# A change to a kernel

A Trainium2 kernel in Tile for eight cores. Each change is traced through the code before it is run; then its result is given, and at the end why.

## The inputs

From the reference program:

~~~python
kernel_name = 'mk_adj_preln_d2_adj_r2_c40eba'
_drawn_inputs = setup_float32
def setup_float32(seed: int=0):
    np.random.seed(seed)
    _w = jnp.asarray
    def _rec_inputs():
        import jax
        import jax.numpy as jnp
        _gk = jax.random.key(0)
        x = -0.0002037 + 1 * jax.random.normal(jax.random.fold_in(_gk, 1), (5000, 128), jnp.float32)
        _a = jax.random.bernoulli(jax.random.fold_in(_gk, 2), 0.0032, (5000, 5000))
        _af = _a.astype(jnp.float32)
        adj = _af
        return (x, adj)
    x, adj = _rec_inputs()
    def _L0_gnn_setup():
        import jax, jax.numpy as jnp
        import numpy as np
        N = 5000
        F = 128
        C = 16
        AL = 0.1
        EPS = 1e-12
        key = jax.random.key(0)
        k1, k2, k3, k4 = jax.random.split(key, 4)
        A = (jax.random.uniform(k1, (N, N)) > 0.99).astype(jnp.float32)
        x = jax.random.normal(k2, (N, F), dtype=jnp.float32)
        h0 = jax.random.normal(k3, (N, F), dtype=jnp.float32)
        labels = jax.random.randint(k4, (N,), 0, C)
        y = jax.nn.one_hot(labels, C, dtype=jnp.float32)
        return {'input': x, 'A': A, 'h0': h0, 'y': y}
    _L0_gnn_all = _L0_gnn_setup()
    _L0_gnn_in = {k: v for k, v in _L0_gnn_all.items() if k in ('h0', 'y')}
    del _L0_gnn_all
    def _L1_gnn_setup():
        import jax, jax.numpy as jnp
        import numpy as np
        N = 4096
        D = 128
        ALPHA = 0.2
        NEG_INF = -9000000000000000.0
        key = jax.random.key(0)
        k1, k2, k3, k4, k5, k6 = jax.random.split(key, 6)
        inputs = jax.random.normal(k1, (N, D), dtype=jnp.float32)
        adj = (jax.random.uniform(k2, (N, N)) < 32.0 / N).astype(jnp.float32)
        adj = jnp.maximum(adj, jnp.eye(N, dtype=jnp.float32))
        cmt_weight = jax.random.uniform(k3, (N, 1), dtype=jnp.float32)
        W = jax.random.normal(k4, (D, D), dtype=jnp.float32) * (1.0 / np.sqrt(D))
        a1 = jax.random.normal(k5, (D, 1), dtype=jnp.float32) * 0.1
        a2 = jax.random.normal(k6, (D, 1), dtype=jnp.float32) * 0.1
        return {'inputs': inputs, 'adj': adj, 'cmt_weight': cmt_weight, 'W': W, 'a1': a1, 'a2': a2}
    _L1_gnn_all = _L1_gnn_setup()
    _L1_gnn_in = {k: v for k, v in _L1_gnn_all.items() if k in ('cmt_weight', 'W', 'a1', 'a2')}
    del _L1_gnn_all
    return {'x': x, 'adj': adj, 'L0_gnn_h0': _L0_gnn_in['h0'], 'L0_gnn_y': _L0_gnn_in['y'], 'L1_gnn_cmt_weight': _L1_gnn_in['cmt_weight'], 'L1_gnn_W': _L1_gnn_in['W'], 'L1_gnn_a1': _L1_gnn_in['a1'], 'L1_gnn_a2': _L1_gnn_in['a2']}
def setup_float32(seed=0):
    import zlib
    import numpy as np
    out = dict(_drawn_inputs(seed))
    spreads = {}
    factors = {'L1_gnn_a1': 3.676}
    for name, (base, spread) in spreads.items():
        noise = np.random.default_rng([zlib.crc32(name.encode()), seed]).standard_normal(out[name].shape)
        drawn = base * np.exp(spread * noise) if base else spread * noise
        out[name] = jnp.asarray(drawn.astype(out[name].dtype))
    for name, factor in factors.items():
        out[name] = (out[name] * factor).astype(out[name].dtype)
    return out
def setup_inputs():
    return {k: jnp.asarray(v).astype(jnp.bfloat16) for k, v in setup_float32(0).items()}
~~~

## The kernel

This version passes the check below.

~~~python
import concourse.bass as bass
from concourse import mybir
from concourse.masks import make_identity
AF = mybir.ActivationFunctionType
ALU = mybir.AluOpType
BF = mybir.dt.bfloat16
F32 = mybir.dt.float32
U16 = mybir.dt.uint16
ET = mybir.EngineType
N, D, C = 5000, 128, 16
NT, NB, P = 40, 5, 128
NR = 8
TAIL = N - P
DUP = NT * P - N
PW = 136
HW_ = PW // 2
F0 = 40.0
EPS = 1e-5
TINY = 1e-30
E1 = 3
def input_shard_spec():
    return {}
def kernel(tc, ins, outs):
    nc = tc.nc
    V, S, G, T = nc.vector, nc.scalar, nc.gpsimd, nc.tensor
    x, adj, h0, y = ins["x"], ins["adj"], ins["L0_gnn_h0"], ins["L0_gnn_y"]
    W, a1, a2 = ins["L1_gnn_W"], ins["L1_gnn_a1"], ins["L1_gnn_a2"]
    out = outs[0]
    pid = nc.partition_id()
    base4 = nc.s_assert_within(pid * 640 + 4 * P - (pid // 7) * DUP, 0, TAIL,
                               skip_runtime_bounds_check_because="4480 + 512 - 120 is the largest value, at pid 7")
    def row0(b):
        return pid * 640 + b * P if b < 4 else base4
    with (
        tc.sbuf_pool(name="cst", bufs=1) as cst,
        tc.sbuf_pool(name="big", bufs=1) as big,
        tc.sbuf_pool(name="rot", bufs=2) as rot,
        tc.sbuf_pool(name="sml", bufs=2) as sml,
        tc.tile_pool(name="drm", bufs=1, space=bass.MemoryType.DRAM) as drm,
        tc.psum_pool(name="pst", bufs=2) as pst,
    ):
        xs = big.tile([P, NT, D], BF, name="xs")
        at = big.tile([P, NB, NT, P], BF, name="at")
        h = big.tile([P, NT, D], BF, name="h")
        attn = cst.tile([P, NB, P], BF, name="attn")
        yt = cst.tile([P, NT, 32], BF, name="yt")
        wn = cst.tile([P, D], BF, name="wn")
        av = cst.tile([P, 2], BF, name="av")
        h0s = cst.tile([P, NB, D], BF, name="h0s")
        V.memset(yt[:], 0.0)
        S.preload_act_table_set("natural_log_exp_and_others")
        XG = ((0, 10), (10, 25), (25, NT))
        for lo, hi in XG:
            hi = min(hi, NT - 1)
            nc.sync.dma_start(out=xs[:, lo:hi, :], in_=x[lo * P:hi * P, :].rearrange("(t p) f -> p t f", p=P))
        nc.scalar.dma_start(out=yt[:, 0:NT - 1, 0:C], in_=y[0:(NT - 1) * P, :].rearrange("(t p) c -> p t c", p=P))
        nc.scalar.dma_start(out=yt[:, NT - 1, 0:C], in_=y[TAIL:N, :])
        nc.scalar.dma_start(out=xs[:, NT - 1, :], in_=x[TAIL:N, :])
        G.dma_start(out=wn[:], in_=W[:, :])
        G.dma_start(out=av[:, 0:1], in_=a2[:, :])
        G.dma_start(out=av[:, 1:2], in_=a1[:, :])
        for b in range(NB):
            cuts = (0, NT - 1) if b < NB - 1 else (0, 32, NT - 1)
            for lo, hi in zip(cuts, cuts[1:]):
                nc.sync.dma_start_transpose(out=at[:, b, lo:hi, :], in_=adj[bass.ds(row0(b), P), lo * P:hi * P])
            if b == 0:
                nc.sync.dma_start(out=attn[:, 0:4, :], in_=adj[bass.ds(row0(0), 4 * P), TAIL:N].rearrange("(b p) f -> p b f", p=P))
                nc.sync.dma_start(out=attn[:, 4, :], in_=adj[bass.ds(row0(4), P), TAIL:N])
                nc.sync.dma_start(out=h0s[:, 0:4, :], in_=h0[bass.ds(row0(0), 4 * P), :].rearrange("(b p) f -> p b f", p=P))
                nc.sync.dma_start(out=h0s[:, 4, :], in_=h0[bass.ds(row0(4), P), :])
        ident = cst.tile([P, P], BF, name="ident")
        make_identity(nc, ident[:])
        idtiny = cst.tile([P, P], BF, name="idtiny")
        V.tensor_scalar(out=idtiny[:], in0=ident[:], scalar1=TINY, scalar2=None, op0=ALU.mult)
        onesb = cst.tile([P, P], BF, name="onesb")
        V.memset(onesb[:], 1.0)
        epst = cst.tile([P, 1], F32, name="epst")
        V.memset(epst[:], EPS)
        val = cst.tile([P, NT], BF, name="val")
        V.memset(val[:], 1.0)
        V.memset(val[0:DUP, NT - 1:NT], 0.0)
        vown = cst.tile([P, NB], F32, name="vown")
        V.tensor_copy(out=vown[:], in_=val[:, bass.ds(pid * NB, NB)])
        y4 = cst.tile([P, 10, P], BF, name="y4")
        own4 = cst.tile([P, NB, P], BF, name="own4")
        wcat = cst.tile([P, D + 2], BF, name="wcat")
        xh = cst.tile([P, NB, D], F32, name="xh")
        x1 = cst.tile([P, NB, D], F32, name="x1")
        x1p = cst.tile([P, NB, D], F32, name="x1p")
        x1d = drm.tile([NB * P, D], F32, name="x1d")
        payf = [cst.tile([P, n, HW_], F32, name=f"payf{k}") for k, n in enumerate((E1, NB - E1))]
        every = [big.tile([P, NR, n, HW_], F32, name=f"every{k}") for k, n in enumerate((E1, NB - E1))]
        for t in payf:
            V.memset(t[:], 0.0)
        rrow = cst.tile([P, NB, P], BF, name="rrow")
        fin = [cst.tile([P, n, D], BF, name=f"fin{k}") for k, n in enumerate((3, 2))]
        gath = [big.tile([P, NR, n, D], BF, name=f"gath{k}") for k, n in enumerate((3, 2))]
        with tc.psum_pool(name="psA", bufs=1) as psA, tc.psum_pool(name="psS", bufs=1) as psS:
            yown = cst.tile([P, NB, 4, 32], BF, name="yown")
            V.tensor_copy(out=yown[:], in_=yt[:, bass.ds(pid * NB, NB), None, :].to_broadcast([P, NB, 4, 32]))
            for q0, q1 in ((0, 8), (8, 10)):
                tp = pst.tile([P, 8, P], BF, name="tp")
                for q in range(q0, q1):
                    T.transpose(tp[:, q - q0, :], yt[:, 4 * q:4 * q + 4, :].rearrange("p a c -> p (a c)"), ident[:])
                V.tensor_copy(out=y4[:, q0:q1, :], in_=tp[:, 0:q1 - q0, :])
            tp = pst.tile([P, 8, P], BF, name="tp")
            for b in range(NB):
                T.transpose(tp[:, b, :], yown[:, b, :, :].rearrange("p a c -> p (a c)"), ident[:])
            V.tensor_copy(out=own4[:], in_=tp[:, 0:NB, :])
            tp = pst.tile([P, 8, P], BF, name="tp")
            T.transpose(tp[:, 0, :], wn[:], ident[:])
            wt = cst.tile([P, P], BF, name="wt")
            V.tensor_copy(out=wt[:], in_=tp[:, 0, :])
            tpf = pst.tile([P, 2], F32, name="tp")
            T.matmul(tpf[:], lhsT=wt[:], rhs=av[:], start=True, stop=True)
            V.tensor_copy(out=wcat[:, 0:D], in_=wn[:])
            V.tensor_copy(out=wcat[:, D:D + 2], in_=tpf[:])
            tp = pst.tile([P, 8, P], BF, name="tp")
            for b in range(NB):
                T.transpose(tp[:, b, :], attn[:, b, :], ident[:])
            V.tensor_copy(out=at[:, :, NT - 1, :], in_=tp[:, 0:NB, :])
            def ln_stats(lo, n):
                st = sml.tile([P, 15, 6], F32, name="st")
                for t in range(n):
                    V.bn_stats(out=st[:, t, :], in_=xs[:, lo + t, :])
                mv = sml.tile([P, 15, 4], F32, name="mv")
                s, d, m2, _ = (mv[:, 0:n, k] for k in range(4))
                V.tensor_tensor(out=d, in0=st[:, 0:n, 1], in1=st[:, 0:n, 4], op=ALU.subtract)
                V.tensor_tensor(out=m2, in0=st[:, 0:n, 2], in1=st[:, 0:n, 5], op=ALU.add)
                V.tensor_tensor(out=s, in0=st[:, 0:n, 1], in1=st[:, 0:n, 4], op=ALU.add)
                V.tensor_tensor(out=d, in0=d, in1=d, op=ALU.mult)
                V.scalar_tensor_tensor(out=m2, in0=d, scalar=32.0, in1=m2, op0=ALU.mult, op1=ALU.add)
                rs = sml.tile([P, 15], F32, name="rs")
                S.activation(out=rs[:, 0:n], in_=m2, func=AF.Ln, scale=1.0 / D, bias=epst[:])
                S.activation(out=rs[:, 0:n], in_=rs[:, 0:n], func=AF.Exp, scale=-0.5)
                nmr = sml.tile([P, 15], F32, name="nmr")
                V.scalar_tensor_tensor(out=nmr[:, 0:n], in0=s, scalar=-0.5, in1=rs[:, 0:n], op0=ALU.mult, op1=ALU.mult)
                return rs, nmr
            def ln_apply(lo, n, rs, nmr):
                kp, kv = n * 3 // 5, n * 4 // 5
                for t in range(n):
                    if t < kv:
                        (G if t < kp else V).tensor_scalar(
                            out=h[:, lo + t, :], in0=xs[:, lo + t, :], scalar1=rs[:, t:t + 1],
                            scalar2=nmr[:, t:t + 1], op0=ALU.mult, op1=ALU.add)
                    else:
                        S.activation(out=h[:, lo + t, :], in_=xs[:, lo + t, :], func=AF.Relu,
                                     scale=rs[:, t:t + 1], bias=nmr[:, t:t + 1])
            def ln_relu(lo, n):
                kv = n * 4 // 5
                V.tensor_scalar(out=h[:, lo:lo + kv, :], in0=h[:, lo:lo + kv, :], scalar1=0.0, scalar2=None, op0=ALU.max)
            THIRDS = ((0, 4, 11), (4, 8, 27), (8, 10, 36))
            tiles = {}
            def scores(b, t):
                q0, q1, _ = THIRDS[t]
                ss = rot.tile([P, 16, P], BF, name="ss", bufs=5)
                ab = rot.tile([P, 16, P], BF, name="ab", bufs=4)
                tiles[b, t] = ss, ab
                sp = [psS.tile([P, 4, P], F32, name=f"sp{g}") for g in range(4)]
                for q in range(q0, q1):
                    for g in range(4):
                        T.matmul(sp[g][:, q - q0, :], lhsT=y4[32 * g:32 * g + 32, q, :],
                                 rhs=own4[32 * g:32 * g + 32, b, :], start=True, stop=True,
                                 tile_position=(32 * g, 0))
                for g in range(4):
                    S.activation(out=ss[:, g:4 * (q1 - q0):4, :], in_=sp[g][:, 0:q1 - q0, :], func=AF.Copy)
            def mult(b, t):
                q0, q1, p0 = THIRDS[t]
                ss, ab = tiles[b, t]
                n, k = 4 * (q1 - q0), p0 - 4 * q0
                G.tensor_tensor(out=ss[:, k:n, :], in0=ss[:, k:n, :], in1=at[:, b, p0:4 * q1, :], op=ALU.mult)
                V.tensor_tensor(out=ss[:, 0:k, :], in0=ss[:, 0:k, :], in1=at[:, b, 4 * q0:p0, :], op=ALU.mult)
            def absol(b, t, part):
                q0, q1, p0 = THIRDS[t]
                ss, ab = tiles[b, t]
                n, k = 4 * (q1 - q0), p0 - 4 * q0
                lo, hi = ((0, k), (k, n))[part]
                V.tensor_scalar(out=ab[:, lo:hi, :].bitcast(U16), in0=ss[:, lo:hi, :].bitcast(U16),
                                scalar1=0x7FFF, scalar2=None, op0=ALU.bitwise_and)
            def prod(b, t):
                q0, q1, _ = THIRDS[t]
                ss, ab = tiles[b, t]
                if t == 0:
                    tiles[b] = psA.tile([P, D], F32, name="acc"), psA.tile([P, 1], F32, name="rsum")
                for j in range(4 * q0, 4 * q1):
                    T.matmul(tiles[b][0][:], lhsT=ss[:, j - 4 * q0, :], rhs=h[:, j, :], start=(j == 0), stop=(j == NT - 1))
            def rowsum(b, t):
                q0, q1, _ = THIRDS[t]
                ss, ab = tiles[b, t]
                for j in range(4 * q0, 4 * q1):
                    T.matmul(tiles[b][1][:], lhsT=ab[:, j - 4 * q0, :], rhs=val[:, j:j + 1], start=(j == 0), stop=(j == NT - 1))
            def chain(b):
                acc, rsum = tiles[b]
                ri = sml.tile([P, 1], F32, name="ri")
                st = sml.tile([P, 6], F32, name="st2")
                mv = sml.tile([P, 2], F32, name="mv2")
                rs = sml.tile([P, 1], F32, name="rs2")
                nmr = sml.tile([P, 1], F32, name="nmr2")
                h2 = sml.tile([P, D], BF, name="h2")
                h2t = sml.tile([P, P], BF, name="h2t")
                f1 = sml.tile([P, 1], F32, name="f1")
                dg = sml.tile([P, P], BF, name="dg")
                pk, bb = (0, b) if b < E1 else (1, b - E1)
                pay = payf[pk][:].bitcast(BF)
                pf = payf[pk][:, bb, D // 2 + 1:D // 2 + 4]
                held = {}
                def s0():
                    V.tensor_scalar(out=ri[:], in0=rsum[:], scalar1=1e-12, scalar2=1.0 / 0.9, op0=ALU.max, op1=ALU.mult)
                def s1():
                    V.reciprocal(out=ri[:], in_=ri[:])
                def s2():
                    V.scalar_tensor_tensor(out=x1[:, b, :], in0=acc[:], scalar=ri[:], in1=xh[:, b, :],
                                           op0=ALU.mult, op1=ALU.add)
                    nc.sync.dma_start(out=x1d[b * P:(b + 1) * P, :], in_=x1[:, b, :])
                def s3():
                    V.bn_stats(out=st[:], in_=x1[:, b, :])
                def s4():
                    V.bn_aggr(out=mv[:], in_=st[:])
                    S.activation(out=rs[:], in_=mv[:, 1:2], func=AF.Ln, bias=epst[:])
                    S.activation(out=rs[:], in_=rs[:], func=AF.Exp, scale=-0.5)
                def s5():
                    V.scalar_tensor_tensor(out=nmr[:], in0=mv[:, 0:1], scalar=-1.0, in1=rs[:], op0=ALU.mult, op1=ALU.mult)
                    S.activation(out=h2[:], in_=x1[:, b, :], func=AF.Relu, scale=rs[:], bias=nmr[:])
                def s6():
                    tp = pst.tile([P, P], BF, name="tp")
                    T.transpose(tp[:], h2[:], ident[:])
                    V.tensor_copy(out=h2t[:], in_=tp[:])
                def s7():
                    wp = held["wp"] = pst.tile([P, D + 2], F32, name="tp")
                    T.matmul(wp[:], lhsT=h2t[:], rhs=wcat[:], start=True, stop=True)
                    V.tensor_scalar(out=f1[:], in0=wp[:, D + 1:D + 2], scalar1=F0, scalar2=-F0, op0=ALU.min, op1=ALU.max)
                    S.activation(out=f1[:], in_=f1[:], func=AF.Exp, scale=0.8)
                    S.activation(out=pf[:, 1:2], in_=wp[:, D:D + 1], func=AF.Exp)
                    S.activation(out=pf[:, 2:3], in_=wp[:, D:D + 1], func=AF.Exp, scale=0.2)
                    V.tensor_scalar(out=pay[:, bb, 0:D], in0=wp[:, 0:D], scalar1=vown[:, b:b + 1], scalar2=None, op0=ALU.mult)
                    V.tensor_copy(out=pf[:, 0:1], in_=wp[:, D:D + 1])
                    G.tensor_copy(out=pay[:, bb, D:D + 1], in_=vown[:, b:b + 1])
                def s8():
                    V.tensor_scalar(out=dg[:], in0=ident[:], scalar1=f1[:], scalar2=None, op0=ALU.mult)
                def s9():
                    rp = pst.tile([P, P], F32, name="tp")
                    T.matmul(rp[:], lhsT=onesb[:], rhs=dg[:], start=True, stop=True)
                    S.activation(out=rrow[:, b, :], in_=rp[:], func=AF.Copy)
                return [s0, s1, s2, s3, s4, s5, s6, s7, s8, s9]
            pending = []
            def step(n=1):
                for _ in range(n):
                    if pending:
                        pending.pop(0)()
            with tc.manual_schedule(engines={ET.PE, ET.Activation, ET.DVE, ET.Pool}):
                for k, (lo, hi) in enumerate(XG):
                    n = hi - lo
                    rs, nmr = ln_stats(lo, n)
                    scores(0, k)
                    ln_apply(lo, n, rs, nmr)
                    if k:
                        ln_relu(XG[k - 1][0], XG[k - 1][1] - XG[k - 1][0])
                ln_relu(XG[2][0], XG[2][1] - XG[2][0])
                V.memset(h[0:DUP, NT - 1, :], 0.0)
                V.scalar_tensor_tensor(out=xh[:], in0=h0s[:], scalar=0.1, in1=xs[:, bass.ds(pid * NB, NB), :],
                                       op0=ALU.mult, op1=ALU.add)
                order = [(b, t) for b in range(NB) for t in range(3)]
                for i in range(len(order) + 2):
                    if 3 <= i < len(order):
                        scores(*order[i])
                    if i < len(order):
                        mult(*order[i])
                        step()
                        absol(*order[i], 0)
                        step()
                    if 1 <= i < len(order) + 1:
                        absol(*order[i - 1], 1)
                        step()
                    if i >= 2:
                        prod(*order[i - 2])
                        rowsum(*order[i - 2])
                        if order[i - 2][1] == 2:
                            step(len(pending))
                            pending = chain(order[i - 2][0])
                step(len(pending))
            nc.sync.dma_start(out=x1p[:], in_=x1d[:].rearrange("(p b) f -> p b f", b=NB))
        with (
            tc.psum_pool(name="ps2", bufs=1, reuse_waits="tile") as ps2,
            tc.collective(replica_groups=[list(range(8))],
                          shared_outs=[t[:] for t in every + gath], sems=4) as cc,
        ):
            for k in range(2):
                cc.remote_dma_broadcast_einops(every[k][:], payf[k][:], remote_sem=cc.sems[k], repeat="R p b f -> S p R b f")
            for k in range(2):
                cc.wait_inc(cc.sems[k], 16, acquire=[every[k][:]])
            for b in range(NB):
                V.tensor_scalar(out=at[:, b, :, :], in0=at[:, b, :, :], scalar1=0.0, scalar2=None, op0=ALU.is_gt)
            accs = ps2.tile([P, NB, 512], F32, name="accs")
            uu = ps2.tile([P, D + 1], F32, name="uu")
            seen = 0
            atr = at[:].rearrange("p b (r c) i -> p b r c i", r=NR)
            for k, n in enumerate((E1, NB - E1)):
                ev = every[k][:].bitcast(BF)
                sc = every[k][:, :, :, D // 2 + 2:D // 2 + 4]
                for r in range(NR):
                    xw = rot.tile([P, 3, NB * P], BF, name="xw")
                    ww = rot.tile([P, 3, NB * P], BF, name="ww")
                    xv, wv = (t[:].rearrange("p t (b i) -> p b t i", b=NB) for t in (xw, ww))
                    for t in range(n):
                        V.tensor_scalar(out=xw[:, t, :], in0=rrow[:].rearrange("p b i -> p (b i)"), scalar1=sc[:, r, t, 0:1],
                                        scalar2=sc[:, r, t, 1:2], op0=ALU.mult, op1=ALU.max)
                    np_ = 1 if (k == 0 or r % 2 == 1) else 0
                    cb = k * E1
                    V.tensor_tensor(out=wv[:, :, 0:n - np_, :], in0=xv[:, :, 0:n - np_, :],
                                    in1=atr[:, :, r, cb:cb + n - np_, :], op=ALU.mult)
                    if np_:
                        G.tensor_tensor(out=wv[:, :, n - 1, :], in0=xv[:, :, n - 1, :], in1=atr[:, :, r, cb + n - 1, :], op=ALU.mult)
                    for t in range(n):
                        last = seen == NT - 1
                        T.matmul(uu[:], lhsT=onesb[:], rhs=ev[:, r, t, 0:D + 1], start=(seen == 0), stop=last)
                        for b in range(NB):
                            T.matmul(accs[:, b, 0:D + 1], lhsT=ww[:, t, b::NB], rhs=ev[:, r, t, 0:D + 1],
                                     start=(seen == 0), stop=False)
                        seen += 1
            us = cst.tile([P, D + 1], BF, name="us")
            V.tensor_copy(out=us[:], in_=uu[:])
            rd = cst.tile([P, NB], F32, name="rd")
            for b in range(NB):
                T.matmul(accs[:, b, 0:D + 1], lhsT=idtiny[:], rhs=us[:], start=False, stop=True)
            for k, (b0, b1) in enumerate(((0, 3), (3, 5))):
                V.reciprocal(out=rd[:, b0:b1], in_=accs[:, b0:b1, D])
                nu = sml.tile([P, 3, D], F32, name="nu")
                for b in range(b0, b1):
                    S.activation(out=nu[:, b - b0, :], in_=accs[:, b, 0:D], func=AF.Relu, scale=rd[:, b:b + 1])
                V.tensor_tensor(out=fin[k][:], in0=nu[:, 0:b1 - b0, :], in1=x1p[:, b0:b1, :], op=ALU.add)
                cc.remote_dma_broadcast_einops(gath[k][:], fin[k][:], remote_sem=cc.sems[2 + k], repeat="R p b f -> S p R b f")
            for k, (b0, b1) in enumerate(((0, 3), (3, 5))):
                cc.wait_inc(cc.sems[2 + k], 16, acquire=[gath[k][:]])
                nb = b1 - b0
                eng = (nc.sync, nc.scalar)[k]
                eng.dma_start(out=out[0:7 * 640, :].rearrange("(r p b) f -> p r b f", r=7, b=NB)[:, :, b0:b1, :],
                              in_=gath[k][:, 0:7, :, :])
                eng.dma_start(out=out[4480:4990, :].rearrange("(p b) f -> p b f", b=NB)[:, b0:b1, :],
                              in_=gath[k][0:102, 7, :, :])
                if k == 0:
                    eng.dma_start(out=out[4990:4992, :][None], in_=gath[k][102:103, 7, 0:2, :])
                    eng.dma_start(out=out[4992:4993, :][None], in_=gath[k][126:127, 7, 2:3, :])
                else:
                    eng.dma_start(out=out[4993:4995, :][None], in_=gath[k][126:127, 7, 0:2, :])
                eng.dma_start(out=out[4995:5000, :][None][:, b0:b1, :], in_=gath[k][127:128, 7, :, :])
~~~

## The check

Each version is built for the chip and then run in the instruction-level simulator with its race detector on. The run must end, and the outputs must be finite and agree with the reference within bounds. A version can fail by a data race, a semaphore race, a deadlock, NaN or inf, wrong values, a read of memory that it has not written, or a refusal by the build. The simulator fills memory that was never written with NaN and refuses most reads of bytes that still belong to an earlier tile. Tile gives a tile its slot at its first write; tiles of one tag take their slots in the order in which the code first writes them, while other ready work may be reordered; a deadlock over slots is found when the kernel is built.

## Change 1, to the kernel above

~~~diff
--- before.py
+++ after.py
@@ -17,7 +17,7 @@
 F0 = 40.0
 EPS = 1e-5
 TINY = 1e-30
-E1 = 3
+E1 = 2
 def input_shard_spec():
     return {}
 def kernel(tc, ins, outs):
@@ -37,7 +37,7 @@
         tc.sbuf_pool(name="rot", bufs=2) as rot,
         tc.sbuf_pool(name="sml", bufs=2) as sml,
         tc.tile_pool(name="drm", bufs=1, space=bass.MemoryType.DRAM) as drm,
-        tc.psum_pool(name="pst", bufs=2) as pst,
+        tc.psum_pool(name="pst", bufs=1) as pst,
     ):
         xs = big.tile([P, NT, D], BF, name="xs")
         at = big.tile([P, NB, NT, P], BF, name="at")
@@ -151,7 +151,8 @@
                 V.tensor_scalar(out=h[:, lo:lo + kv, :], in0=h[:, lo:lo + kv, :], scalar1=0.0, scalar2=None, op0=ALU.max)
             THIRDS = ((0, 4, 11), (4, 8, 27), (8, 10, 36))
             tiles = {}
-            def scores(b, t):
+            rsums = psA.tile([P, 8], F32, name="rsums")
+            def scores(b, t, mid=lambda: None):
                 q0, q1, _ = THIRDS[t]
                 ss = rot.tile([P, 16, P], BF, name="ss", bufs=5)
                 ab = rot.tile([P, 16, P], BF, name="ab", bufs=4)
@@ -164,6 +165,8 @@
                                  tile_position=(32 * g, 0))
                 for g in range(4):
                     S.activation(out=ss[:, g:4 * (q1 - q0):4, :], in_=sp[g][:, 0:q1 - q0, :], func=AF.Copy)
+                    if g == 1:
+                        mid()
             def mult(b, t):
                 q0, q1, p0 = THIRDS[t]
                 ss, ab = tiles[b, t]
@@ -181,14 +184,14 @@
                 q0, q1, _ = THIRDS[t]
                 ss, ab = tiles[b, t]
                 if t == 0:
-                    tiles[b] = psA.tile([P, D], F32, name="acc"), psA.tile([P, 1], F32, name="rsum")
+                    tiles[b] = psA.tile([P, D], F32, name="acc", bufs=2), rsums[:, b:b + 1]
                 for j in range(4 * q0, 4 * q1):
                     T.matmul(tiles[b][0][:], lhsT=ss[:, j - 4 * q0, :], rhs=h[:, j, :], start=(j == 0), stop=(j == NT - 1))
             def rowsum(b, t):
                 q0, q1, _ = THIRDS[t]
                 ss, ab = tiles[b, t]
                 for j in range(4 * q0, 4 * q1):
-                    T.matmul(tiles[b][1][:], lhsT=ab[:, j - 4 * q0, :], rhs=val[:, j:j + 1], start=(j == 0), stop=(j == NT - 1))
+                    T.matmul(tiles[b][1], lhsT=ab[:, j - 4 * q0, :], rhs=val[:, j:j + 1], start=(j == 0), stop=(j == NT - 1))
             def chain(b):
                 acc, rsum = tiles[b]
                 ri = sml.tile([P, 1], F32, name="ri")
@@ -205,7 +208,7 @@
                 pf = payf[pk][:, bb, D // 2 + 1:D // 2 + 4]
                 held = {}
                 def s0():
-                    V.tensor_scalar(out=ri[:], in0=rsum[:], scalar1=1e-12, scalar2=1.0 / 0.9, op0=ALU.max, op1=ALU.mult)
+                    V.tensor_scalar(out=ri[:], in0=rsum, scalar1=1e-12, scalar2=1.0 / 0.9, op0=ALU.max, op1=ALU.mult)
                 def s1():
                     V.reciprocal(out=ri[:], in_=ri[:])
                 def s2():
@@ -216,37 +219,51 @@
                     V.bn_stats(out=st[:], in_=x1[:, b, :])
                 def s4():
                     V.bn_aggr(out=mv[:], in_=st[:])
+                def s4a():
                     S.activation(out=rs[:], in_=mv[:, 1:2], func=AF.Ln, bias=epst[:])
                     S.activation(out=rs[:], in_=rs[:], func=AF.Exp, scale=-0.5)
                 def s5():
                     V.scalar_tensor_tensor(out=nmr[:], in0=mv[:, 0:1], scalar=-1.0, in1=rs[:], op0=ALU.mult, op1=ALU.mult)
+                def s5a():
                     S.activation(out=h2[:], in_=x1[:, b, :], func=AF.Relu, scale=rs[:], bias=nmr[:])
                 def s6():
-                    tp = pst.tile([P, P], BF, name="tp")
+                    tp = held["tp"] = pst.tile([P, P], BF, name="tp")
                     T.transpose(tp[:], h2[:], ident[:])
-                    V.tensor_copy(out=h2t[:], in_=tp[:])
+                def s6a():
+                    V.tensor_copy(out=h2t[:], in_=held["tp"][:])
                 def s7():
                     wp = held["wp"] = pst.tile([P, D + 2], F32, name="tp")
                     T.matmul(wp[:], lhsT=h2t[:], rhs=wcat[:], start=True, stop=True)
+                def s7a():
+                    wp = held["wp"]
                     V.tensor_scalar(out=f1[:], in0=wp[:, D + 1:D + 2], scalar1=F0, scalar2=-F0, op0=ALU.min, op1=ALU.max)
-                    S.activation(out=f1[:], in_=f1[:], func=AF.Exp, scale=0.8)
-                    S.activation(out=pf[:, 1:2], in_=wp[:, D:D + 1], func=AF.Exp)
-                    S.activation(out=pf[:, 2:3], in_=wp[:, D:D + 1], func=AF.Exp, scale=0.2)
                     V.tensor_scalar(out=pay[:, bb, 0:D], in0=wp[:, 0:D], scalar1=vown[:, b:b + 1], scalar2=None, op0=ALU.mult)
                     V.tensor_copy(out=pf[:, 0:1], in_=wp[:, D:D + 1])
                     G.tensor_copy(out=pay[:, bb, D:D + 1], in_=vown[:, b:b + 1])
+                def s7b():
+                    S.activation(out=f1[:], in_=f1[:], func=AF.Exp, scale=0.8)
+                    S.activation(out=pf[:, 1:2], in_=pf[:, 0:1], func=AF.Exp)
+                    S.activation(out=pf[:, 2:3], in_=pf[:, 0:1], func=AF.Exp, scale=0.2)
                 def s8():
                     V.tensor_scalar(out=dg[:], in0=ident[:], scalar1=f1[:], scalar2=None, op0=ALU.mult)
                 def s9():
-                    rp = pst.tile([P, P], F32, name="tp")
-                    T.matmul(rp[:], lhsT=onesb[:], rhs=dg[:], start=True, stop=True)
-                    S.activation(out=rrow[:, b, :], in_=rp[:], func=AF.Copy)
-                return [s0, s1, s2, s3, s4, s5, s6, s7, s8, s9]
-            pending = []
-            def step(n=1):
-                for _ in range(n):
-                    if pending:
-                        pending.pop(0)()
+                    held["rp"] = pst.tile([P, P], F32, name="tp")
+                    T.matmul(held["rp"][:], lhsT=onesb[:], rhs=dg[:], start=True, stop=True)
+                def s9a():
+                    S.activation(out=rrow[:, b, :], in_=held["rp"][:], func=AF.Copy)
+                return {(1, "a"): s0, (1, "b"): s1, (1, "c"): s2, (2, "v"): s3, (2, "a"): s4, (3, "m"): s4a,
+                        (3, "v"): s5, (3, "e"): s5a, (4, "p"): s6, (4, "v"): s6a, (4, "q"): s7,
+                        (5, "v"): s7a, (5, "e"): s7b, (5, "b"): s8, (5, "q"): s9, (6, "m"): s9a}
+            live = []
+            def slot(i, name):
+                for i0, c in live:
+                    if (i - i0, name) in c:
+                        c[i - i0, name]()
+            halves = [(b, k) for b in range(NB) for k in range(2)]
+            def mask():
+                b, k = halves.pop(0)
+                lo, hi = 20 * k, 20 * k + 20
+                V.tensor_scalar(out=at[:, b, lo:hi, :], in0=at[:, b, lo:hi, :], scalar1=0.0, scalar2=None, op0=ALU.is_gt)
             with tc.manual_schedule(engines={ET.PE, ET.Activation, ET.DVE, ET.Pool}):
                 for k, (lo, hi) in enumerate(XG):
                     n = hi - lo
@@ -260,24 +277,34 @@
                 V.scalar_tensor_tensor(out=xh[:], in0=h0s[:], scalar=0.1, in1=xs[:, bass.ds(pid * NB, NB), :],
                                        op0=ALU.mult, op1=ALU.add)
                 order = [(b, t) for b in range(NB) for t in range(3)]
-                for i in range(len(order) + 2):
-                    if 3 <= i < len(order):
-                        scores(*order[i])
-                    if i < len(order):
+                last = len(order)
+                for i in range(last + 8):
+                    if 3 <= i < last:
+                        scores(*order[i], mid=lambda: slot(i, "m"))
+                    else:
+                        slot(i, "m")
+                    slot(i, "p")
+                    slot(i, "v")
+                    slot(i, "e")
+                    if i < last:
                         mult(*order[i])
-                        step()
+                    slot(i, "a")
+                    if i < last:
                         absol(*order[i], 0)
-                        step()
-                    if 1 <= i < len(order) + 1:
+                    slot(i, "b")
+                    if 1 <= i < last + 1:
                         absol(*order[i - 1], 1)
-                        step()
-                    if i >= 2:
+                    slot(i, "c")
+                    if 2 <= i < last + 2:
                         prod(*order[i - 2])
                         rowsum(*order[i - 2])
                         if order[i - 2][1] == 2:
-                            step(len(pending))
-                            pending = chain(order[i - 2][0])
-                step(len(pending))
+                            live.append((i, chain(order[i - 2][0])))
+                    slot(i, "q")
+                    if i >= last:
+                        mask()
+                while halves:
+                    mask()
             nc.sync.dma_start(out=x1p[:], in_=x1d[:].rearrange("(p b) f -> p b f", b=NB))
         with (
             tc.psum_pool(name="ps2", bufs=1, reuse_waits="tile") as ps2,
@@ -288,8 +315,6 @@
                 cc.remote_dma_broadcast_einops(every[k][:], payf[k][:], remote_sem=cc.sems[k], repeat="R p b f -> S p R b f")
             for k in range(2):
                 cc.wait_inc(cc.sems[k], 16, acquire=[every[k][:]])
-            for b in range(NB):
-                V.tensor_scalar(out=at[:, b, :, :], in0=at[:, b, :, :], scalar1=0.0, scalar2=None, op0=ALU.is_gt)
             accs = ps2.tile([P, NB, 512], F32, name="accs")
             uu = ps2.tile([P, D + 1], F32, name="uu")
             seen = 0
@@ -298,8 +323,8 @@
                 ev = every[k][:].bitcast(BF)
                 sc = every[k][:, :, :, D // 2 + 2:D // 2 + 4]
                 for r in range(NR):
-                    xw = rot.tile([P, 3, NB * P], BF, name="xw")
-                    ww = rot.tile([P, 3, NB * P], BF, name="ww")
+                    xw = rot.tile([P, NB - E1, NB * P], BF, name="xw")
+                    ww = rot.tile([P, NB - E1, NB * P], BF, name="ww")
                     xv, wv = (t[:].rearrange("p t (b i) -> p b t i", b=NB) for t in (xw, ww))
                     for t in range(n):
                         V.tensor_scalar(out=xw[:, t, :], in0=rrow[:].rearrange("p b i -> p (b i)"), scalar1=sc[:, r, t, 0:1],
~~~

### Trace

1. The hunks in order.
 - `E1` 3→2: shapes of `payf`, `every`, and the `pk, bb` split.
 - `pst` bufs 2→1.
 - New tile `rsums` `[P, 8]` F32; `scores` gains `mid`, called after the second `sp` copy.
 - `acc` bufs=2; row sums go to `rsums[:, b:b + 1]`.
 - `chain` is split into smaller functions keyed by (offset, name); tag `tp` crosses these through `held`; the two Exps that read `wp` now read `pf[:, 0:1]`.
 - `step` is replaced by `slot`/`live`; `mask` takes halves of `at`.
 - The main loop runs `last + 8` trips.
 - The `is_gt` loop after the collective wait is removed.
 - `xw`, `ww` middle dimension becomes `NB - E1`.

2. PSUM space. `tp` is at most 8·128·2 = 2048 bytes, so one bank. `psA` holds two `acc` banks and one `rsums` bank; `psS` holds four. The total is 1+3+4 = 8. Later `accs` takes 5·512·4 bytes = five banks and `uu` one, so 1+6 = 7. Both fit.

3. `E1` = 2. `payf` becomes n=2 and n=3. Blocks 0,1 go to (0,0),(0,1); blocks 2,3,4 to (1,0),(1,1),(1,2). Each `every[k]` follows its `payf[k]`. In the attention loop, for k=0, n=2, `np_`=1: Vector multiplies column 0 and Pool column 1. For k=1, `cb`=2: with even r Vector takes 2..4; with odd r Vector takes 2,3 and Pool takes `cb + n - 1` = 4. Columns 0..4 are covered once. `NB - E1` = 3 holds n=3, and for n=2 the plane t=2 is neither written nor read. `seen` runs 8·2+8·3 = 40, so `last` fires at 39. `fin`/`gath` use their own (3,2). SBUF sums of `payf` and `every` are unchanged.

4. Do both waits of 16 still fit? The waits already used 16 for payloads of three and two blocks alike, on `cc.sems[0]` and `cc.sems[1]`; the change swaps the two sizes and leaves the number of broadcasts per semaphore at one. The value does not follow the block count.

5. Does a shared `rsums` bank spoil a sum? `rowsum(b, t)` issues `start=(j == 0)` on column b. The Trainium skill's PSUM page says such a start clears written bits across the bank on the quadrants, not data. `rowsum(b,2)` ends column b at i=3b+4 and `rowsum(b+1,0)` opens at i=3b+5, so two groups are never open together. Column b keeps its data for `s0`. Nothing reads columns 5..7.

6. Does `s0` collide with the next `rowsum` in that bank? `s0` is at (1,"a"), i=3b+5, written before `rowsum(b+1,0)` of the same trip. It reads the same tile in the same bank, so Tile makes the matmul wait for the Vector read, and makes `s0` wait for `rowsum(b,2)`. Ordered both ways.

7. The `acc` slots. `acc` for b+1 is first written at i=3b+5 in the second slot, `s2` reads `acc` b at (1,"c") in the same trip, and b+2 first writes at i=3b+8, after that read. No wait cycle.

8. Can one `tp` slot deadlock? The setup tiles are each transposed and then copied out by Vector before the next is needed; `tpf` needs `wt`, which is the copy that frees the preceding tile. In the chains, i0=3b+4.
 - `s6` at offset 4 "p", freed by `s6a` at 4 "v".
 - `s7` at 4 "q", freed by `s7a` at 5 "v".
 - `s9` at 5 "q", freed by `s9a` at 6 "m".
 - The next chain's `s6` is at its offset 4, which is offset 7 of this one.

 `s7b` does not read `wp`, so nothing holds `wp` past `s7a`. Every release precedes the next first write in program order.

9. Is the order inside a chain right? The trip order is m, p, v, e, mult, a, absol, b, absol, c, prod, q. Offset 1: `s0`, `s1`, `s2`. Offset 2: `s3`, `s4`. Offset 3: `s4a`, `s5`, `s5a`. Offset 4: `s6`, `s6a`, `s7`. Offset 5: `s7a`, `s7b`, `s8`, `s9`. `s8` uses `f1` after its Exp at "e". Two chains overlap, offsets 4..6 of b with 1..3 of b+1; each `sml` tag is first written in block order, and a value such as `rs` lives only inside offset 3. Two buffers suffice.

10. Are all entries reached? For b=0, i0=4 and `s9a` runs at i=10, inside `scores(*order[10])`. For b=2, i0=10 and `s9a` runs at i=16, in the else branch. For b=4, i0=16 and `s9a` is due at i=22; `range(23)` ends at 22. The lambda reads the current `i` at once. In the first phase `mid` is the empty default.

11. Does `mid` block the Activation queue? `s4a` needs `mv` from the previous trip; `s9a` needs the `s9` matmul, queued on PE before this trip's score matmuls. Neither waits on the remaining `sp` copies. Vector's `s5` follows `s4a`. All waits point backwards.

12. Are the operands of `s7b` written? `pf[:, 0:1]` is written by the Vector copy in `s7a` in F32, the same `wp` column as before. `pf` words 65..67 do not touch `pay` elements 0..128. `sc` reads words 66,67, written by the two Exps. Pool reads only `vown`, in SBUF, so no PSUM operand is on Pool.

13. Does the moved `is_gt` disturb `mult`? The last `mult` is at i=14; masks start at i=15. Pool may still be reading `at`, but Tile tracks that read as a hazard on the same tile. Trips 15..22 mask eight halves, the `while` two more: 5 blocks × (0..20, 20..40). Later products read `at` through `atr` on the same tile. No wait left with the removed loop: both `wait_inc` lines remain. The in-place operand pair is the identical pattern, and values 0/1 stay 0/1.

14. `ss` lives from scores to `prod` two trips later, against five buffers; `ab` from `absol` to `rowsum`, against four. `last` is rebound only after the main loop has finished.

15. Weighing: no step leaves an unordered access, a missing write or a wait cycle. The riskiest new arrangement is the single `tp` slot with the shared `rsums` bank; `(5, "v"): s7a` before `(5, "q"): s9`, and `s0` at "a" before `rowsum`, close it. The forecast is a pass.

Verdict before the run: it passes the check (chance of passing: 88 in 100).

### Result

The version passed the check.

## Why change 1 passed

A near version read memory that it had not written, or went out of bounds:

~~~text
concourse.bass_interp.WorkerFailure: Worker process crashed during simulation: 1 (exit code 1), 2 (exit code 1), 3 (exit code 1), 4 (exit code 1), 5 (exit code 1), 6 (exit code 1), 7 (exit code 1), 8 (exit code 1)
Worker 1 raised RuntimeError: Attempt to read data for sbuf tensor f1_578 (id: 66) accessed memory that's uninitialized
(The other workers' errors are in this exception's `raised`, and on stderr.)
~~~

From that version to this one:

~~~diff
--- before.py
+++ after.py
@@ -254,5 +254,5 @@
                 return {(1, "a"): s0, (1, "b"): s1, (1, "c"): s2, (2, "v"): s3, (2, "a"): s4, (3, "m"): s4a,
                         (3, "v"): s5, (3, "e"): s5a, (4, "p"): s6, (4, "v"): s6a, (4, "q"): s7,
-                        (5, "v"): s7a, (5, "m"): s7b, (5, "a"): s8, (5, "q"): s9, (6, "m"): s9a}
+                        (5, "v"): s7a, (5, "e"): s7b, (5, "b"): s8, (5, "q"): s9, (6, "m"): s9a}
             live = []
             def slot(i, name):
~~~

The break is in the order between `s7a` and `s7b`, two of the three pieces of the old `s7`. `s7b` runs `S.activation(out=f1[:], in_=f1[:], func=AF.Exp, scale=0.8)` in place and reads `pf[:, 0:1]`; `s7a` is to write both before it: nothing else writes `f1` earlier, and `pf[:, 0:1]` holds only the zeros of the `payf` memset until then. Each loop trip calls the slots in the order m, p, v, e, a, b, c, q.

The near version had `(5, "v"): s7a, (5, "m"): s7b`. In that trip `slot(i, "m")` runs inside `scores`, or in the `else` branch, before `slot(i, "v")`. The Exp was therefore issued before any instruction had written `f1`, and no earlier write existed for Tile to wait on. The message names exactly this: a read of `f1_578`, "uninitialized", in worker 1; all eight workers crashed, but the errors of the other seven are not printed. It names no instruction; by the code the first Exp of `s7b` is the only one that reads `f1` before `s7a` writes it, first for block 0 in trip i = 9.

The passing version has `(5, "v"): s7a, (5, "e"): s7b, (5, "b"): s8`, so the clamp writes `f1`, the Exp follows, and `dg` is built from it afterwards. In the kernel before the change the clamp and this Exp stood in one `s7`, in that order, followed by `s8`; the other two Exps read `wp` there, not `pf[:, 0:1]`. The rule that decides, first write before first read in written order, comes from the code and the message.

The trace in hindsight. The forecast was right. Step 9 decided it: it sets out the trip order and lists offset 5 as `s7a`, `s7b`, `s8`, `s9`; step 12 adds that `pf[:, 0:1]` is written in `s7a`. Step 15 names the single `tp` slot and the `rsums` bank as the riskiest, while the near version fell on `f1`. The pass settles the `tp` slot doubt of step 8 for the build and the shared bank of steps 5 and 6 for the simulator; a chip was not run.

To carry over. When one function is split into pieces keyed to named points of a loop trip, list those points in the order the trip calls them and check that each piece that reads a tile comes after the piece that first writes it.
